# A change to a kernel

A Trainium2 kernel in raw Bass. Each change is traced through the code before it is run; then its result is given, and at the end why.

## The inputs

The reference program's inputs, by name, type and shape:

~~~text
L0_attn_x: float32 [16, 256, 128]
L0_attn_W_theta: float32 [32, 128]
L0_attn_W_phi: float32 [32, 128]
L0_attn_W_g: float32 [128, 128]
L0_ffn_w1_w: float32 [512, 128]
L0_ffn_w1_s: float32 [512]
L0_ffn_w2_w: float32 [512, 128]
L0_ffn_w2_s: float32 [512]
L0_ffn_h1_w: float32 [512, 512]
L0_ffn_h1_s: float32 [512]
L0_ffn_h2_w: float32 [512, 512]
L0_ffn_h2_s: float32 [512]
L0_ffn_w3_w: float32 [128, 512]
L0_ffn_w3_s: float32 [128]
L1_attn_W_Q: float32 [128, 128]
L1_attn_W_K: float32 [128, 128]
L1_attn_W_V: float32 [128, 128]
L1_attn_W_O: float32 [128, 128]
L1_ffn_Wr: float32 [8, 128]
L1_ffn_A: float32 [8, 64, 128]
L1_ffn_Bw: float32 [8, 128, 64]
~~~

## The kernel

This version passes the check below. Parts that the changes do not touch are left out, as marked.

~~~python
from contextlib import ExitStack
from dataclasses import dataclass, field
import numpy as np
import concourse.bass as bass
from concourse import mybir
F32 = mybir.dt.float32
F32R = mybir.dt.float32r
BF16 = mybir.dt.bfloat16
ALU = mybir.AluOpType
ACT = mybir.ActivationFunctionType
AX = mybir.AxisListType.X
NB = 16
S = 256
D = 128
HID = 512
NC = 8
TC = 512
NH = 16
DHEAD = 8
EPS = 1e-5
NEG = -1.0e30
SCALE = float(1.0 / np.sqrt(np.float32(DHEAD)))
PARTS = [(0, 1024), (1024, 3072), (3072, 5632)]
# ... lines 24 to 36 left out
    i: int = 0
    x: int = 0
    emptied: list = field(default_factory=list)
    emptied2: list = field(default_factory=list)
    given: object = None
    src: object = None
    at: dict = field(default_factory=dict)
    done: float = 0.0
TAKES = {
    "weights": [("V", 3.0)], "scan": [("A", 2.0)], "second_parts": [("V", 0.4)], "flag": [("P", 0.1), ("V", 0.1)],
    "mark": [("P", 1.0)], "stat": [("V", 2.1)], "power": [("G", 1.9)], "norm": [("V", 1.0), ("G", 1.8)], "norm_a": [("A", 1.6)],
    "xtf": [("P", 0.5), ("A", 0.6), ("V", 0.7)], "xta": [("P", 0.5), ("A", 0.6)], "xtp": [("P", 0.5), ("A", 0.6)],
    "up": [("P", 0.95)], "silu": [("A", 0.65)], "mul": [("V", 0.75)], "split": [("A", 0.6), ("V", 0.69)],
    "hid": [("P", 0.93)], "gelu": [("A", 0.65)], "down": [("P", 0.93)], "y": [("A", 0.6)],
    "back": [("P", 0.5), ("V", 0.75)], "theta": [("P", 1.0), ("A", 0.6)], "phi": [("P", 0.6), ("A", 0.45)],
    "pg": [("P", 0.5), ("A", 0.35)], "att0": [("P", 1.1), ("V", 0.7)],
    "logit": [("P", 0.6), ("V", 2.3)], "tanh": [("A", 0.25)], "gate": [("V", 0.4)], "scale": [("G", 3.4)],
    "mix": [("P", 2.3), ("V", 0.5)], "expert": [("P", 1.1), ("V", 0.7)], "qk": [("P", 1.0), ("V", 0.7)],
    "turned": [("G", 1.4)], "cast0": [("A", 0.62), ("S", 1.0), ("D", 6.0)], "rest0": [("G", 1.3)],
    "cast1": [("A", 0.62), ("S", 1.0), ("D", 6.0)], "rest1": [("G", 1.3), ("S", 1.0), ("D", 6.0)],
    "reloc": [("S", 2.0), ("D", 6.0)], "value": [("P", 1.0), ("A", 0.6)], "vexp": [("A", 0.4)],
    "ones": [("G", 3.0)],
    "pass1": [("P", 0.5), ("V", 0.95)], "peak": [("V", 0.6)],
    "max_out": [("P", 0.25), ("V", 0.3), ("S", 1.0), ("D", 2.6)],
    "pass2": [("P", 0.32), ("A", 0.7), ("G", 0.65)], "weigh": [("P", 0.95), ("A", 0.38)],
    "ot_out": [("S", 0.5), ("D", 5.0)], "vl_in": [("S", 0.9), ("D", 5.0)], "recip": [("V", 1.75)],
    "norm_out": [("G", 0.75)], "proj": [("P", 0.6), ("V", 0.45)], "store": [("S", 0.5)],
}
KINDS = {"up": "r", "hid": "r", "down": "r", "pass1": "h", "pass2": "h"}
TABLES = {"silu": "silu", "gelu": "gelu", "pass2": "exp"}
WAKE = 0.15
AHEAD = 0.0
KEPT = 4
QUEUED = 1.5
LEAD = 14
QUEUE = [(0, 0), (0, 1), (0, 2)] + [(p, c - 3 * p) for c in range(3, NC) for p in (0, 1)] + [(1, 5), (1, 6), (1, 7)]
class Ring:
    def __init__(self, ids):
        self.ids, self.i = list(ids), -1
        self.free = {k: [] for k in self.ids}
    def get(self, order):
        while True:
            for k in range(len(self.ids)):
                i = self.ids[(self.i + 1 + k) % len(self.ids)]
                free = self.free[i]
                if free is not None and order.left(free) <= order.clock["P"] + AHEAD:
                    self.i = self.ids.index(i)
                    self.free[i] = None
                    return i, free
            yield
class Order:
    def __init__(self):
        self.steps, self.count = [], {}
        self.clock = dict.fromkeys("PVAGS", 0.0)
# ... lines 91 to 93 left out
        self.gr = Ring(range(3))
# ... lines 95 to 101 left out
        self.bank = [[] for _ in range(6)]
# ... lines 103 to 108 left out
        self.first = None
        self.turn = {"prep": 0, "reloc": 0, "peaks": 0, "probs": 0}
        self.qfree = [None] * KEPT
        self.vfree = [None] * KEPT
        self.otfree = [[], []]
        self.vcfree = [[], []]
        self.hmfree = []
        self.pbfree = [[], [], [], []]
        self.outs = [0] * NC
        self.scaled = 0
        self.table = self.pe = ""
        self.lay()
    def put(self, name, **k):
        n = self.count.get(name, 0)
        self.count[name] = n + 1
        st = Step(name, n, **k)
        self.steps.append(st)
        src = list(st.src) if isinstance(st.src, (list, tuple)) else [st.src]
        if name in ("hid", "down"):
            src = src[st.x:st.x + 2]
        t = max([s.at["A"] if s.name in ("cast0", "cast1") else s.done for s in src if s is not None] + [self.left(st.emptied), 0.0 if name == "pass2" else self.left(st.emptied2)])
        for eng, us in TAKES[name]:
            if eng == "D":
                t += us
                continue
            if eng == "P":
                kind = KINDS.get(name, "f")
                us += 0.08 * (kind != self.pe)
                self.pe = kind
            if eng == "A" and name in TABLES:
                us += 1.3 * (TABLES[name] != self.table)
                self.table = TABLES[name]
            if eng == "A" and name == "tanh" and self.table == "silu":
                us += 1.3
                self.table = "gelu"
            s0 = max(t, self.clock[eng])
            self.note(eng, s0, s0 + us, name)
            st.at[eng] = self.clock[eng] = s0 + us
            t = st.at[eng] + WAKE
        st.done = t
        return st
    def note(self, eng, a, z, name):
        pass
    def left(self, steps):
        return max([s.at["A"] if s.name == "pass2" else s.at["P"] + 0.5 if s.name == "logit" else s.done
                    for s in steps or []] + [0.0])
    def add(self, prio, job):
        self.jobs.append((prio, len(self.steps), job))
    def run(self):
        while self.jobs:
            n = len(self.steps)
            self.jobs.sort(key=lambda j: (j[0]() if callable(j[0]) else j[0], j[1]))
            for j in list(self.jobs):
                if next(j[2], "end") == "end":
                    self.jobs.remove(j)
                if len(self.steps) > n:
                    break
            else:
                self.clock["P"] += 0.1
    def until(self, t):
        while self.clock["P"] + AHEAD < t:
            yield
    def single(self):
        while True:
            ok = [b for b in range(6) if self.bank[b] is not None and self.left(self.bank[b]) <= self.clock["P"] + AHEAD]
            if ok:
                b = min(ok, key=lambda b: self.left(self.bank[b]))
                free, self.bank[b] = self.bank[b], None
                return b, free
            yield
    def pair(self, eng):
        while True:
            for b in (4, 2, 0):
                if self.clock[eng] < self.clock["P"] + QUEUED and self.bank[b] is not None and self.bank[b + 1] is not None and self.left(self.bank[b] + self.bank[b + 1]) <= self.clock["P"] + AHEAD:
                    return b
            yield
    def layer_norm(self, kind, c, src):
        i, free = yield from self.lnr.get(self)
        st = self.put("stat", kind=kind, c=c, i=i, emptied=free, src=src)
        yield from self.until(st.done - 0.5)
        st = self.put("power", kind=kind, c=c, i=i, x=self.scaled, src=st)
        self.scaled += kind == "n"
        yield from self.until(st.done - 0.5)
        nm = self.put("norm_a" if kind == "n" else "norm", kind=kind, c=c, i=i, src=st)
        yield from self.until(nm.done)
        return i, nm
    def feed(self, s, box):
        p, c = box["ffn"]
        while p and c not in self.l0_done:
            yield
        i, nm = yield from self.layer_norm("f", c, None)
        b, free = yield from self.sr.get(self)
        xt = self.put("xtf", c=c, s=s, i=i, b=b, emptied=free, src=nm)
        self.lnr.free[i] = [xt]
        self.sr.free[b] = [xt]
        box["xt"] = xt
    def next_feed(self, s):
        if not self.queue:
            return None
        box = {"ffn": self.queue.pop(0)}
        self.add(1, self.feed(s, box))
        return box
    def stream(self, s):
        box = self.next_feed(s)
        while box:
            p, c = box["ffn"]
            first = (p, c) == QUEUE[0]
            while "xt" not in box:
                yield
            xt = box["xt"]
            yield from self.until(xt.done)
            parts, last = [], None
            for j in range(4):
                b, free = yield from self.single()
                b2, free2 = yield from self.single()
                mm = self.put("up", c=c, j=j, s=s, b=b, b2=b2, emptied=free, emptied2=free2, src=xt)
                g, gfree = yield from self.gr.get(self)
                si = self.put("silu", c=c, j=j, b=b, i=g, emptied=gfree, src=mm)
                h = self.put("mul", c=c, j=j, b=b2, i=g, src=si)
                self.bank[b], self.bank[b2] = [si], [h]
                if last is not None:
                    parts.append(self.put("split", c=c, j=j - 1, s=s, g=0, i=last.i, src=last))
                    self.gr.free[last.i] = [parts[-1]]
                last = h
                if first and j < 2:
                    self.put("weights", j=1 + j)
# ... lines 235 to 272 left out
    def ending(self, p, c, b, mm):
        _, free = yield from self.yr.get(self)
        y = self.put("y", c=c, b=b, src=mm, emptied=free)
        self.bank[b] = [y]
        yield from self.until(y.done)
        b, free = yield from self.sr.get(self)
        bk = self.put("back", c=c, b=b, emptied=free, src=y)
        self.sr.free[b] = [bk]
        self.yr.free[0] = [bk]
        self.add(2, self.first_moe(c, bk) if p else self.attn0(c, bk))
    def normed_T(self, kind, c, src):
        yield from self.until(src.done - 0.5)
        i, nm = yield from self.layer_norm(kind, c, src)
        x, xfree = yield from self.xtr.get(self)
        b, free = yield from self.sr.get(self)
        xt = self.put("xta", c=c, i=i, x=x, b=b, emptied=free, emptied2=xfree, src=nm)
        self.lnr.free[i] = [xt]
        self.sr.free[b] = [xt]
        yield from self.until(xt.done)
        return x, xt
    def attn0(self, c, src):
# ... lines 294 to 314 left out
        self.l0_done.add(c)
    def moe(self, c, src, kind):
        x, xt = yield from self.normed_T(kind, c, src)
        n, nfree = yield from self.moer.get(self)
# ... lines 319 to 327 left out
        _, gfree = yield from self.gar.get(self)
# ... lines 329 to 337 left out
        self.xtr.free[x] = [o]
        self.moer.free[n] = [o]
        self.sr.free[b] = [o]
        return o
    def first_moe(self, c, src):
        o = yield from self.moe(c, src, "m")
        yield from self.prepare(c, o)
    def prepare(self, c, src):
        sr = self.sr
        yield from self.until(src.done - 0.5)
        i, nm = yield from self.layer_norm("p", c, src)
        x, xfree = yield from self.xpr.get(self)
        b, free = yield from sr.get(self)
        xt = self.put("xtp", c=c, i=i, x=x, b=b, emptied=free, emptied2=xfree, src=nm)
        self.lnr.free[i] = [xt]
        sr.free[b] = [xt]
        yield from self.until(xt.done)
        while self.turn["prep"] != c:
            yield
        yield from self.rope.get(self)
        a = None
        for side in (1, 0):
            for n in range(2):
                if a is not None:
                    yield from self.until(a.at["G"] - 1.0)
                b, free = yield from sr.get(self)
                mm = self.put("qk", c=c, g=side, j=n, x=x, b=b, emptied=free, src=xt)
                sr.free[b] = [mm]
                yield
            a = self.put("turned", c=c, g=side, src=mm)
            for cast, rest in (("cast0", "rest0"), ("cast1", "rest1")):
                yield from self.until(a.done - 0.3)
                a = self.put(cast, c=c, g=side, src=a)
                a = self.put(rest, c=c, g=side, src=a)
        self.rope.free[0] = []
        self.turn["prep"] += 1
        b, free = yield from sr.get(self)
        va = self.put("value", c=c, x=x, b=b, emptied=free)
        sr.free[b] = [va]
        self.xpr.free[x] = [va]
        for h in range(2):
            self.add(6, self.attend(2 * c + h, a, va))
    def opening(self):
        for n in range(KEPT):
            m = 1 if n < 3 else 2
            while len(self.dead) < m:
                yield
            yield from self.until(self.dead[m - 1].done)
            self.qfree[n] = self.vfree[n] = [self.put("ones", i=n, x=m, src=self.dead[m - 1])]
    def attend(self, u, prep, va):
        while self.turn["reloc"] != u or self.qfree[u % KEPT] is None:
            yield
# ... lines 390 to 399 left out
    def lead(self):
        return 5.5 if self.count.get("pass1", 0) < self.count.get("pass2", 0) + LEAD else 6.5
    def peaks(self, u, rl):
        while self.turn["peaks"] != u:
            yield
        yield from self.until(rl.done)
        for i in range(8):
            k = yield from self.pair("V")
            p1 = self.put("pass1", u=u, g=i, src=rl, b=k, emptied=self.bank[k] + self.bank[k + 1])
            self.bank[k] = self.bank[k + 1] = [p1]
            yield
        self.turn["peaks"] += 1
        self.add(3.5, self.maxima(u, p1))
    def maxima(self, u, p1):
        yield from self.until(p1.done - 0.3)
        pk = self.put("peak", u=u, src=p1, emptied=self.hmfree)
        yield from self.until(pk.done)
        b, free = yield from self.sr.get(self)
        mx = self.put("max_out", u=u, b=b, emptied=free, src=pk)
        self.hmfree = [mx]
        self.sr.free[b] = [mx]
        yield from self.until(mx.done)
        self.add(6, self.probs(u, mx))
    def probs(self, u, mx):
# ... lines 424 to 446 left out
        self.add(5, self.fin(u, self.last_weigh))
    def weigh(self, u, g):
        b, free = yield from self.sr.get(self)
        w = self.put("weigh", u=u, g=g, b=b, emptied=free, emptied2=self.otfree[u % 2])
        self.sr.free[b] = [w]
        self.pbfree[2 * g % 4] = self.pbfree[2 * g % 4 + 1] = [w]
        self.last_weigh = w
# ... lines 454 to 464 left out
        on = self.put("norm_out", u=u, src=rc)
# ... lines 466 to 475 left out
    def lay(self):
        self.put("weights", j=0)
        self.add(3, self.stream(0))
        self.add(3, self.stream(1))
        self.add(4, self.opening())
        self.run()
class Once:
    def __init__(self, e, seen=None):
        self.e, self.seen = e, dict(seen or {})
    def wait_ge(self, sem, n):
        if n > 0 and self.seen.get(id(sem), 0) < n:
            self.e.wait_ge(sem, n)
            self.seen[id(sem)] = n
def build(nc, I, out):
    order = Order()
    with ExitStack() as ctx:
        def sb(name, shape, dt=F32):
            return ctx.enter_context(nc.sbuf_tensor(name, shape, dt))
        def sem(name):
            return ctx.enter_context(nc.semaphore(name))
        X = sb("X", [128, 32, D])
        IDN = sb("IDN", [128, 128])
        IDB = sb("IDB", [128, 128], BF16)
        IM = sb("IM", [128, 2, 128], BF16)
        MK = sb("MK", [128, 2, 2, 128], BF16)
        SC = sb("SC", [128, 17])
        TH = sb("TH", [128, 32])
        PG = sb("PG", [128, 160])
        WR = sb("WR", [128, 8])
        AE = sb("AE", [128, 4, 128])
        BT = sb("BT", [128, 4, 128])
        WQ = sb("WQ", [128, 5, 128])
        WO = sb("WO", [128, 128])
        TRI = sb("TRI", [128, 8, 8])
        COS = sb("COS", [128, S])
        SIN = sb("SIN", [128, S])
        MHALF = sb("MHALF", [128, 4])
        ST = sb("ST", [128, 3, 4, 6])
        MV = sb("MV", [128, 3, 4, 2])
        VE = sb("VE", [128, 3, 4])
        RS = sb("RS", [128, 3, 4])
        NR = sb("NR", [128, 3, 4])
        XN = sb("XN", [128, 3, 4, 128])
        XT = sb("XT", [128, 2, TC])
        LG = sb("LG", [128, 2, 2, 8])
        CP = sb("CP", [128, 2, 8, 8])
        CQ = sb("CQ", [128, 2, 8, 8])
        RK = sb("RK", [128, 2, 8])
        SM = sb("SM", [128, 4, 2, 8])
        MXS = sb("MXS", [128, 2])
        GS = sb("GS", [128, 2, 2, 4])
        GA = sb("GA", [128, 8, 128])
        WB = sb("WB", [128, 2, 2, 128])
        FL = sb("FL", [128, 3])
        FS = sb("FS", [128, 4])
        FI = sb("FI", [1, 1], mybir.dt.int32)
        Y = sb("Y", [128, TC])
        THT = sb("THT", [32, TC])
        PH = sb("PH", [128, 4, 160])
        MM = sb("MM", [32, 2, 128])
        XP = sb("XP", [128, 2, TC])
        RA = sb("RA", [128, 2, TC])
        MX = sb("MX", [128, 2, 3, NH])
        HM = sb("HM", [128, 2, 2, NH], BF16)
        MT = sb("MT", [32, 2, S], BF16)
        def staged(stack, name, shape, dt=F32):
            return stack.enter_context(nc.sbuf_tensor(name, shape, dt))
# ... lines 543 to 545 left out
        VS = sb("VS", [128, 32, 128])
        CB = sb("CB", [128, 2, 3, TC], BF16)
        first = ExitStack()
        XH, XL, PH_, PL_ = {}, {}, {}, {}
# ... lines 550 to 555 left out
        G = staged(first, "G", [128, 3, TC])
        WH = staged(first, "WH", [128, 5632], F32R)
        WL = staged(first, "WL", [128, 5632], F32R)
        first.close()
        QS, KS, VA = {}, {}, {}
# ... lines 561 to 564 left out
        PB = sb("PB", [128, 4, 3, 2, 128])
        OT = [sb(f"OT{n}", [128, 4, S]) for n in range(2)]
        VC = sb("VC", [128, 2, S])
        LC = sb("LC", [128, 2, S])
        PSA = ctx.enter_context(nc.psum_tensor("PSA", [128, 8, 512], F32))
        DQ = nc.dram_tensor("dq", [NB, 6, 2, 8, 8, S], BF16)
        DKK = nc.dram_tensor("dk", [NB, 6, 2, 8, 8, S], BF16)
        DO = nc.dram_tensor("do", [NB, 4, 32, 4, S], F32)
# ... lines 573 to 580 left out
        p_xtf, p_up, p_hid, p_down, p_back = (sem(n) for n in ("p_xtf", "p_up", "p_hid", "p_down", "p_back"))
        p_xta, p_theta, p_phi, p_pg, p_att0 = (sem(n) for n in ("p_xta", "p_theta", "p_phi", "p_pg", "p_att0"))
        p_logit, p_mix, p_expert, p_xtp, p_qk = (sem(n) for n in ("p_logit", "p_mix", "p_expert", "p_xtp", "p_qk"))
        p_value, p_max, p_pass1, p_pass2, p_weigh = (
            sem(n) for n in ("p_value", "p_max", "p_pass1", "p_pass2", "p_weigh"))
        p_proj, p_flag = sem("p_proj"), sem("p_flag")
        a_xh, a_silu, a_gelu, a_hi, a_y, a_wh = (sem(n) for n in ("a_xh", "a_silu", "a_gelu", "a_hi", "a_y", "a_wh"))
        a_xn, a_xt, a_theta, a_phi, a_pg, a_tanh = (
            sem(n) for n in ("a_xn", "a_xt", "a_theta", "a_phi", "a_pg", "a_tanh"))
        a_xp, a_value, a_vexp, a_prob, a_ot, a_scan, a_cast = (
            sem(n) for n in ("a_xp", "a_value", "a_vexp", "a_prob", "a_ot", "a_scan", "a_cast"))
        v_stat, v_xn, v_xl, v_h, v_lo, v_x = (sem(n) for n in ("v_stat", "v_xn", "v_xl", "v_h", "v_lo", "v_x"))
        v_wh, v_wl, v_sec, v_flag = (sem(n) for n in ("v_wh", "v_wl", "v_sec", "v_flag"))
        v_lg, v_rank, v_gs, v_wb = (sem(n) for n in ("v_lg", "v_rank", "v_gs", "v_wb"))
        v_turn, v_mx, v_peak, v_mt, v_rc = (sem(n) for n in ("v_turn", "v_mx", "v_peak", "v_mt", "v_rc"))
        g_c, g_rs, g_nr, g_xn, g_ones, g_ga, g_turn, g_rest, g_sel, g_on = (
            sem(n) for n in ("g_c", "g_rs", "g_nr", "g_xn", "g_ones", "g_ga", "g_turn", "g_rest", "g_sel", "g_on"))
        xin = I["x"].rearrange("b (c p) d -> p (b c) d", p=128)
        xout = out.rearrange("b (c p) d -> p (b c) d", p=128)
        n_w4 = 11 * 16
        n_dk = 6 * 16
        def bank(i):
            return PSA[:, i, :]
        def chunk(c):
            return X[:, 4 * c:4 * c + 4, :].rearrange("p a d -> p (a d)")
        def cut(t, k):
            return t[:, TC * k:TC * k + TC]
        nth_down, k = {}, 0
        for st in order.steps:
# ... lines 610 to 613 left out
        for st in order.steps:
# ... lines 615 to 618 left out
        def emptied(w, steps):
            for st in steps:
                m = st.n + 1
                if st.name == "xtf":
                    w.wait_ge(v_xl, m)
                elif st.name == "xta":
                    w.wait_ge(a_xt, m)
# ... lines 626 to 629 left out
                elif st.name == "mul":
                    w.wait_ge(v_h, m)
                elif st.name == "split":
                    w.wait_ge(v_lo, m)
                elif st.name == "y":
                    w.wait_ge(a_y, m)
                elif st.name in ("back", "att0", "expert", "proj"):
                    w.wait_ge(v_x, nth_x[id(st)])
                elif st.name == "flag":
                    w.wait_ge(v_flag, m)
# ... lines 640 to 663 left out
        def wh_done(w, part):
            if part == 0:
                w.wait_ge(v_wh, 1)
            else:
                w.wait_ge(a_wh, part)
        def ffns_dead(w, n):
            for st in order.dead[:n]:
                w.wait_ge(p_down, nth_down[id(st)])
        def tensor(e, w, steps, lo):
            def term(o, col, hi, low, part, first, last):
                e.matmul(o, WH[:, col:col + 128], hi, start=first, stop=False)
                if lo:
                    w.wait_ge(v_wl, part + 1)
                    e.matmul(o, WL[:, col:col + 128], hi, start=False, stop=False)
                return e.matmul(o, WH[:, col:col + 128], low, start=False, stop=last)
            for st in steps:
                n, c, b, u, g = st.n, st.c, st.b, st.u, st.g
                if st.name in ("xtf", "xta", "xtp"):
                    if st.src.name == "norm_a":
                        w.wait_ge(a_xn, st.src.n + 1)
                    else:
                        w.wait_ge(v_xn, st.src.n + 1)
                        w.wait_ge(g_xn, st.src.n + 1)
                    w.wait_ge(s_w[0], 32)
                    emptied(w, st.emptied)
                    for j in range(4):
                        t = e.transpose(PSA[:, b, 128 * j:128 * j + 128], XN[:, st.i, j, :], IDN[:, :])
                    t.then_inc({"xtf": p_xtf, "xta": p_xta, "xtp": p_xtp}[st.name], 1)
                elif st.name == "up":
                    j = st.j
                    w.wait_ge(v_xl, st.src.n + 1)
                    wh_done(w, 0)
                    emptied(w, st.emptied)
# ... lines 697 to 699 left out
                elif st.name == "hid":
                    H, L = PH_[st.s, "ab"[g]], PL_[st.s, "ab"[g]]
# ... lines 702 to 709 left out
                elif st.name == "down":
                    H, L = PH_[st.s, "a"], PL_[st.s, "a"]
# ... lines 712 to 766 left out
                elif st.name == "mix":
                    w.wait_ge(g_ga, 8 * st.src.n + 8)
                    emptied(w, st.emptied)
                    for h in range(2):
# ... lines 771 to 792 left out
                elif st.name == "pass1":
                    K, Q = KS[u % KEPT], QS[u % KEPT]
                    w.wait_ge(s_qs[u % KEPT], 64 * (u // KEPT + 1))
                    w.wait_ge(g_c, 4)
                    emptied(w, st.emptied)
                    for k in range(2):
# ... lines 799 to 809 left out
                elif st.name == "max_out":
                    w.wait_ge(v_peak, 3 * st.src.n + 3)
                    emptied(w, st.emptied)
                    T = PSA[0:32, b, 0:128].bitcast(BF16)
# ... lines 814 to 817 left out
                elif st.name == "pass2":
                    K, Q = KS[u % KEPT], QS[u % KEPT]
# ... lines 820 to 829 left out
                elif st.name == "weigh":
                    V = VA[u % KEPT]
                    w.wait_ge(g_sel, 8 * u + 2 * g + 2)
                    w.wait_ge(a_vexp, u + 1)
                    emptied(w, st.emptied)
                    for k in range(2):
                        for v in range(4):
                            P = PB[:, (2 * g + v // 2) % 4, :, v % 2, :]
# ... lines 838 to 840 left out
                elif st.name == "proj":
                    w.wait_ge(g_on, st.src.n + 1)
                    emptied(w, st.emptied)
                    for k in range(2):
# ... lines 845 to 847 left out
        def vector(e, w):
            for st in order.steps:
                n, c, b, i, u, g = st.n, st.c, st.b, st.i, st.u, st.g
                if st.name == "stat":
                    w.wait_ge(s_x[c], 16)
                    w.wait_ge(v_x, ages[id(st)])
                    for s in st.emptied:
                        w.wait_ge({"xtf": p_xtf, "xta": p_xta, "xtp": p_xtp}[s.name], s.n + 1)
                    for j in range(4):
                        t = e.bn_stats(ST[:, i, j, :], X[:, 4 * c + j, :])
                    t.then_inc(v_stat, 1)
                    w.wait_ge(v_stat, 3 * n + 1)
                    for j in range(4):
                        t = e.bn_aggr(MV[:, i, j, :], ST[:, i, j, :])
                    t.then_inc(v_stat, 1)
                    w.wait_ge(v_stat, 3 * n + 2)
                    e.tensor_scalar(VE[:, i, :], MV[:, i, :, 1], EPS, None, ALU.add).then_inc(v_stat, 1)
                elif st.name == "norm":
                    w.wait_ge(g_rs, st.src.n + 1)
                    for j in range(2, 4):
                        t = e.tensor_scalar(XN[:, i, j, :], X[:, 4 * c + j, :], MV[:, i, j, 0:1], RS[:, i, j:j + 1],
                                            ALU.subtract, ALU.mult)
                    t.then_inc(v_xn, 1)
                elif st.name == "xtf":
                    w.wait_ge(a_xh, n + 1)
                    e.tensor_tensor(XL[st.s][:, :], bank(b), XH[st.s][:, :], ALU.subtract).then_inc(v_xl, 1)
                elif st.name == "mul":
                    w.wait_ge(p_up, 2 * n + 2)
                    w.wait_ge(a_silu, n + 1)
                    w.wait_ge(s_w[0], 32)
                    e.scalar_tensor_tensor(out=G[:, i, :], in0=bank(b), scalar=SC[:, 4 + st.j:5 + st.j],
                                           in1=G[:, i, :], op0=ALU.mult, op1=ALU.mult).then_inc(v_h, 1)
                elif st.name == "split":
                    dst, h = "aba"[g], (G[:, i, :] if g == 0 else bank(b))
                    w.wait_ge(a_hi, n + 1)
                    e.tensor_tensor(cut(PL_[st.s, dst], st.j), h, cut(PH_[st.s, dst], st.j),
                                    ALU.subtract).then_inc(v_lo, 1)
                elif st.name == "back":
                    w.wait_ge(p_back, n + 1)
                    w.wait_ge(v_x, ages[id(st)])
                    e.scalar_tensor_tensor(out=chunk(c), in0=bank(b), scalar=0.5, in1=chunk(c), op0=ALU.mult,
                                           op1=ALU.add).then_inc(v_x, 1)
                elif st.name in ("att0", "expert"):
                    w.wait_ge({"att0": p_att0, "expert": p_expert}[st.name], n + 1)
                    w.wait_ge(v_x, ages[id(st)])
                    e.tensor_tensor(chunk(c), bank(b), chunk(c), ALU.add).then_inc(v_x, 1)
                elif st.name == "proj":
                    w.wait_ge(p_proj, n + 1)
                    w.wait_ge(v_x, ages[id(st)])
                    half = X[:, 2 * u:2 * u + 2, :].rearrange("p a d -> p (a d)")
                    e.tensor_tensor(half, PSA[:, b, 0:256], half, ALU.add).then_inc(v_x, 1)
                elif st.name == "weights":
                    a, z = PARTS[st.j]
# ... lines 901 to 913 left out
                elif st.name == "logit":
                    L = LG[:, i, :, :]
# ... lines 916 to 927 left out
                    before = TRI[:, :, :].rearrange("p (o i) j -> p o i j", o=1).to_broadcast([128, 2, 8, 8])
                    e.tensor_tensor(CQ[:, :, :, :], CQ[:, :, :, :], before, ALU.mult).then_inc(v_rank, 1)
                    w.wait_ge(v_rank, 8 * n + 2)
                    e.tensor_tensor(CP[:, :, :, :], CP[:, :, :, :], CQ[:, :, :, :], ALU.add).then_inc(v_rank, 1)
                    w.wait_ge(v_rank, 8 * n + 3)
                    e.tensor_reduce(RK[:, :, :], CP[:, :, :, :], AX, ALU.add).then_inc(v_rank, 1)
                    w.wait_ge(v_rank, 8 * n + 4)
                    e.tensor_scalar(SM[:, 2, :, :], RK[:, :, :], 2.0, 0.25, ALU.is_lt, ALU.mult).then_inc(v_rank, 1)
                    w.wait_ge(v_rank, 8 * n + 5)
                    e.scalar_tensor_tensor(out=SM[:, 0, :, :], in0=L, scalar=2.0, in1=SM[:, 2, :, :], op0=ALU.mult,
                                           op1=ALU.mult).then_inc(v_rank, 1)
                    w.wait_ge(v_rank, 8 * n + 6)
                    e.tensor_reduce(MXS[:, :], SM[:, 0, :, :], AX, ALU.add).then_inc(v_rank, 1)
# ... lines 941 to 944 left out
                elif st.name == "gate":
                    w.wait_ge(a_tanh, st.src.n + 1)
                    for p in range(2):
                        R = slice(64 * p, 64 * p + 64)
                        e.scalar_tensor_tensor(
                            out=GS[R, i, :, :], in0=SM[R, 1, :, :].rearrange("p h (c t) -> p h c t", t=2)[:, :, :, p],
                            scalar=1.0, in1=SM[R, 2, :, :].rearrange("p h (c t) -> p h c t", t=2)[:, :, :, p],
                            op0=ALU.add, op1=ALU.mult).then_inc(v_gs, 1)
                elif st.name == "mix":
                    w.wait_ge(p_mix, n + 1)
# ... lines 955 to 959 left out
                elif st.name == "qk":
                    w.wait_ge(p_qk, n + 1)
                    w.wait_ge(s_w[4], n_w4)
                    w.wait_ge(g_rest, 2 * (n // 2))
                    T = (COS, SIN)[st.j][:, :].rearrange("p (o s) -> p o s", o=1).to_broadcast([128, 2, S])
                    e.tensor_tensor(RA[:, st.j, :].rearrange("p (h s) -> p h s", h=2),
                                    bank(b).rearrange("p (h s) -> p h s", h=2), T, ALU.mult).then_inc(v_turn, 1)
                elif st.name == "pass1":
                    w.wait_ge(p_pass1, n + 1)
# ... lines 969 to 971 left out
                elif st.name == "peak":
                    M = MX[:, u % 2, :, :]
# ... lines 974 to 977 left out
                    w.wait_ge(v_peak, 3 * n + 1)
                    e.tensor_scalar(HM[:, :, 0, :], M[:, 0:2, :], -1.0, None, ALU.mult).then_inc(v_peak, 1)
                    w.wait_ge(v_peak, 3 * n + 2)
                    e.scalar_tensor_tensor(out=HM[:, :, 1, :], in0=M[:, 0:2, :], scalar=-1.0, in1=HM[:, :, 0, :],
                                           op0=ALU.mult, op1=ALU.subtract).then_inc(v_peak, 1)
                elif st.name == "max_out":
                    w.wait_ge(p_max, n + 1)
                    if u >= 2:
                        w.wait_ge(s_m[(u - 2) % KEPT], 32 * ((u - 2) // KEPT + 1))
                    e.tensor_copy(MT[:, u % 2, :], PSA[0:32, b, 0:128].bitcast(BF16)).then_inc(v_mt, 1)
                elif st.name == "recip":
                    w.wait_ge(s_vl[u % 2], 32 * (u // 2 + 1))
                    e.reciprocal(LC[:, u % 2, :], LC[:, u % 2, :]).then_inc(v_rc, 1)
        def scalar(e, w):
            for st in order.steps:
                n, c, b, i, u, g = st.n, st.c, st.b, st.i, st.u, st.g
                if st.name == "norm_a":
                    w.wait_ge(g_nr, 2 * n + 2)
                    for j in range(4):
                        t = e.activation(XN[:, i, j, :], X[:, 4 * c + j, :], ACT.Identity, bias=NR[:, i, j:j + 1],
                                         scale=RS[:, i, j:j + 1])
                    t.then_inc(a_xn, 1)
                elif st.name == "xtf":
                    w.wait_ge(p_xtf, n + 1)
                    e.activation(XH[st.s][:, :], bank(b), ACT.Copy).then_inc(a_xh, 1)
                elif st.name == "silu":
                    w.wait_ge(p_up, 2 * n + 1)
                    w.wait_ge(s_w[0], 32)
                    for s in st.emptied:
                        w.wait_ge(v_lo, s.n + 1)
                    e.activation(G[:, i, :], bank(b), ACT.Silu, scale=SC[:, st.j:st.j + 1]).then_inc(a_silu, 1)
                elif st.name == "gelu":
                    w.wait_ge(p_hid, n + 1)
                    k = 8 + 4 * g + st.j
                    e.activation(bank(b), bank(b), ACT.Gelu, scale=SC[:, k:k + 1]).then_inc(a_gelu, 1)
                elif st.name == "split":
                    dst = "aba"[g]
                    if g == 0:
                        w.wait_ge(v_h, st.src.n + 1)
                    else:
                        w.wait_ge(a_gelu, st.src.n + 1)
                    e.activation(cut(PH_[st.s, dst], st.j), G[:, i, :] if g == 0 else bank(b), ACT.Copy).then_inc(a_hi, 1)
                elif st.name == "y":
                    w.wait_ge(p_down, nth_down[id(st.src)])
                    w.wait_ge(p_back, n)
                    e.activation(Y[:, :], bank(b), ACT.Copy, scale=SC[:, 16:17]).then_inc(a_y, 1)
                elif st.name == "weights" and st.j:
                    a, z = PARTS[st.j]
# ... lines 1026 to 1032 left out
                elif st.name == "xta":
                    w.wait_ge(p_xta, n + 1)
                    for s in st.emptied2:
                        w.wait_ge({"phi": p_phi, "expert": p_expert}[s.name], s.n + 1)
                    e.activation(XT[:, st.x, :], bank(b), ACT.Copy).then_inc(a_xt, 1)
                elif st.name == "theta":
# ... lines 1039 to 1046 left out
                elif st.name == "pg":
                    w.wait_ge(p_pg, n + 1)
                    e.activation(MM[:, :, :].rearrange("p a d -> p (a d)"), PSA[0:32, b, 0:256], ACT.Copy,
                                 scale=float(1.0 / np.sqrt(128.0))).then_inc(a_pg, 1)
                elif st.name == "tanh":
                    w.wait_ge(v_rank, 8 * st.src.n + 8)
# ... lines 1053 to 1058 left out
                elif st.name in ("cast0", "cast1"):
                    k = 2 * n + (1 if st.name == "cast0" else 2)
                    if st.name == "cast0":
                        w.wait_ge(g_turn, n + 1)
                        w.wait_ge(s_dk[(c - 1) % 2][g], n_dk * ((c + 1) // 2))
                    else:
                        w.wait_ge(g_rest, 2 * n + 1)
                    e.activation(CB[:, g, k - 2 * n - 1, :], RA[:, 0, :], ACT.Copy).then_inc(a_cast, 1)
                elif st.name == "value":
# ... lines 1068 to 1071 left out
                elif st.name == "vexp":
                    w.wait_ge(a_value, st.src.n + 1)
                    w.wait_ge(g_ones, min(u, KEPT - 1) + 1)
                    for s in st.emptied:
                        if s.name == "weigh":
# ... lines 1077 to 1080 left out
                elif st.name == "pass2":
# ... lines 1082 to 1085 left out
                    e.activation(PB[:, n % 4, :, :, :].rearrange("p t l q -> p l t q"),
                                 PSA[:, b:b + 2, 0:384].rearrange("p l (t q) -> p l t q", t=3), ACT.Exp,
                                 scale=SCALE).then_inc(a_prob, 1)
                elif st.name == "weigh":
                    w.wait_ge(p_weigh, n + 1)
# ... lines 1091 to 1094 left out
        def gpsimd(e, w):
            e.memset(FS[:, 3:4], 1.0).then_inc(g_c, 1)
            e.memset(MHALF[:, :], -0.5).then_inc(g_c, 1)
            for st in order.steps:
                n, c, i, u, g = st.n, st.c, st.i, st.u, st.g
                if st.name == "power":
                    w.wait_ge(g_c, 2)
                    w.wait_ge(v_stat, 3 * st.src.n + 3)
                    e.tensor_tensor(RS[:, i, :], VE[:, i, :], MHALF[:, :], ALU.pow).then_inc(g_rs, 1)
                    if st.kind == "n":
                        w.wait_ge(g_rs, n + 1)
                        e.tensor_tensor(NR[:, i, :], MV[:, i, :, 0], RS[:, i, :], ALU.mult).then_inc(g_nr, 1)
                        w.wait_ge(g_nr, 2 * st.x + 1)
                        e.tensor_scalar(NR[:, i, :], NR[:, i, :], -1.0, 1.0, ALU.mult, ALU.mult).then_inc(g_nr, 1)
                elif st.name == "norm":
                    w.wait_ge(g_rs, st.src.n + 1)
                    for j in range(2):
                        t = e.tensor_scalar(XN[:, i, j, :], X[:, 4 * c + j, :], MV[:, i, j, 0:1], RS[:, i, j:j + 1],
                                            ALU.subtract, ALU.mult)
                    t.then_inc(g_xn, 1)
                elif st.name == "mark":
                    w.wait_ge(s_w[0], 32)
                    e.tensor_copy(IDB[:, :], IDN[:, :])
                    w.wait_ge(s_w[4], n_w4)
                    e.tensor_copy(IM[:, :, :].rearrange("p a q -> p (a q)"),
                                  GA[:, 0:2, :].rearrange("p a q -> p (a q)")).then_inc(g_c, 1)
                    for k in range(2):
                        t = e.tensor_copy(MK[:, :, k, :], GA[:, 2:4, :])
                    t.then_inc(g_c, 1)
                elif st.name == "ones":
                    ffns_dead(w, st.x)
                    e.memset(KS[i][:, :, :], 1.0)
                    e.memset(VA[i][:, :, :, :], 1.0).then_inc(g_ones, 1)
                elif st.name == "scale":
                    w.wait_ge(v_gs, 2 * n + 2)
                    w.wait_ge(g_c, 4)
                    for s in st.emptied:
                        w.wait_ge(p_mix, s.n + 1)
                    for h in range(2):
                        for k in range(4):
                            e.tensor_scalar(GA[:, 4 * h + k, :], AE[:, k, :], GS[:, i, h, k:k + 1], 1.0, ALU.mult,
                                            ALU.mult).then_inc(g_ga, 1)
                elif st.name == "turned":
                    w.wait_ge(v_turn, 2 * n + 2)
                    e.tensor_tensor(RA[:, 0, :], RA[:, 0, :], RA[:, 1, :], ALU.add).then_inc(g_turn, 1)
                elif st.name == "rest0":
                    w.wait_ge(a_cast, 2 * n + 1)
                    e.tensor_tensor(RA[:, 0, :], RA[:, 0, :], CB[:, g, 0, :], ALU.subtract).then_inc(g_rest, 1)
                elif st.name == "rest1":
                    w.wait_ge(a_cast, 2 * n + 2)
                    e.tensor_tensor(CB[:, g, 2, :], RA[:, 0, :], CB[:, g, 1, :], ALU.subtract).then_inc(g_rest, 1)
                elif st.name == "pass2":
                    P = PB[:, n % 4, 0:2, :, :].rearrange("p t l q -> p (t l) q")
                    w.wait_ge(a_prob, n + 1)
                    e.affine_select(out=P, in_=P, compare_op=ALU.is_ge, fill=0.0, base=0,
                                    pattern=[[0, 4], [1, 128]], channel_multiplier=-1).then_inc(g_sel, 1)
                elif st.name == "norm_out":
                    w.wait_ge(v_rc, st.src.n + 1)
                    e.tensor_tensor(VC[:, u % 2, :], VC[:, u % 2, :], LC[:, u % 2, :], ALU.mult).then_inc(g_on, 1)
        def sync(e, w):
            e.dma_start(X[:, 0:4, :], xin[:, 0:4, :]).then_inc(s_x[0], 16)
# ... lines 1156 to 1170 left out
            def spread(st, part):
                for h in range(2):
                    to = (DQ, DKK)[st.g][2 * st.c + h, places[st.g][part]].rearrange("t l w g s -> (l w g) t s")
                    m = to.shape[1]
                    e.dma_start(to, CB[:, st.g, part, S * h:S * h + S].rearrange("p (o s) -> p o s", o=1).to_broadcast(
                        [128, m, S])).then_inc(s_dk[st.c % 2][st.g], 16)
            for st in order.steps:
# ... lines 1178 to 1184 left out
                elif st.name == "rest1":
                    w.wait_ge(g_rest, 2 * n + 2)
                    spread(st, 2)
                elif st.name == "reloc":
                    for side in range(2):
                        w.wait_ge(s_dk[c % 2][side], n_dk * (c // 2 + 1))
                    w.wait_ge(g_ones, min(u, KEPT - 1) + 1)
                    for s in st.emptied:
                        if s.name == "pass2":
# ... lines 1194 to 1218 left out
        split = next(i for i, st in enumerate(order.steps) if st.name == "mark")
        @block.sync
        def _(e):
            sync(e, Once(e))
        @block.tensor
        def _(e):
            w = Once(e)
            tensor(e, w, order.steps[:split], True)
            w.wait_ge(v_flag, 1)
            some = e.value_load(FI[0:1, 0:1], min_val=0, max_val=128)
            with e.If(some > 0):
                tensor(e, Once(e, w.seen), order.steps[split:], True)
            with e.Else():
                tensor(e, Once(e, w.seen), order.steps[split:], False)
        @block.vector
        def _(e):
            vector(e, Once(e))
        @block.scalar
        def _(e):
            scalar(e, Once(e))
        @block.gpsimd
        def _(e):
            gpsimd(e, Once(e))
def kernel(**inputs):
# ... lines 1243 to 1245 left out
    T = lambda a: np.ascontiguousarray(a.T)
    def rows(a):
        return np.ascontiguousarray(a.reshape(-1, 128, a.shape[1]).transpose(1, 0, 2).reshape(128, -1))
# ... lines 1249 to 1265 left out
    both = lambda a: np.concatenate([a[rows2].transpose(1, 0, 2)] * 2, axis=0)
# ... lines 1267 to 1277 left out
    I = {k: nc.dram_tensor(f"in_{k}", v.shape, mybir.dt.from_np(v.dtype), kind="ExternalInput").ap()
         for k, v in arrays.items()}
    out = nc.dram_tensor("out_0", (NB, S, D), F32, kind="ExternalOutput").ap()
# ... lines 1281 to 1284 left out
~~~

## The check

Each version is built for the chip and then run in the instruction-level simulator with its race detector on. The run must end, and the outputs must be finite and agree with the reference within bounds. A version can fail by a data race, a semaphore race, a deadlock, NaN or inf, wrong values, a read of memory that it has not written, or a refusal by the build. The simulator fills memory that was never written with NaN and refuses most reads of bytes that still belong to an earlier tile.

## Change 1, to the kernel above

~~~diff
--- before.py
+++ after.py
@@ -43,24 +43,23 @@
     at: dict = field(default_factory=dict)
     done: float = 0.0
 TAKES = {
-    "weights": [("V", 3.0)], "scan": [("A", 2.0)], "second_parts": [("V", 0.4)], "flag": [("P", 0.1), ("V", 0.1)],
-    "mark": [("P", 1.0)], "stat": [("V", 2.1)], "power": [("G", 1.9)], "norm": [("V", 1.0), ("G", 1.8)], "norm_a": [("A", 1.6)],
-    "xtf": [("P", 0.5), ("A", 0.6), ("V", 0.7)], "xta": [("P", 0.5), ("A", 0.6)], "xtp": [("P", 0.5), ("A", 0.6)],
-    "up": [("P", 0.95)], "silu": [("A", 0.65)], "mul": [("V", 0.75)], "split": [("A", 0.6), ("V", 0.69)],
-    "hid": [("P", 0.93)], "gelu": [("A", 0.65)], "down": [("P", 0.93)], "y": [("A", 0.6)],
-    "back": [("P", 0.5), ("V", 0.75)], "theta": [("P", 1.0), ("A", 0.6)], "phi": [("P", 0.6), ("A", 0.45)],
-    "pg": [("P", 0.5), ("A", 0.35)], "att0": [("P", 1.1), ("V", 0.7)],
-    "logit": [("P", 0.6), ("V", 2.3)], "tanh": [("A", 0.25)], "gate": [("V", 0.4)], "scale": [("G", 3.4)],
-    "mix": [("P", 2.3), ("V", 0.5)], "expert": [("P", 1.1), ("V", 0.7)], "qk": [("P", 1.0), ("V", 0.7)],
-    "turned": [("G", 1.4)], "cast0": [("A", 0.62), ("S", 1.0), ("D", 6.0)], "rest0": [("G", 1.3)],
-    "cast1": [("A", 0.62), ("S", 1.0), ("D", 6.0)], "rest1": [("G", 1.3), ("S", 1.0), ("D", 6.0)],
-    "reloc": [("S", 2.0), ("D", 6.0)], "value": [("P", 1.0), ("A", 0.6)], "vexp": [("A", 0.4)],
-    "ones": [("G", 3.0)],
-    "pass1": [("P", 0.5), ("V", 0.95)], "peak": [("V", 0.6)],
-    "max_out": [("P", 0.25), ("V", 0.3), ("S", 1.0), ("D", 2.6)],
-    "pass2": [("P", 0.32), ("A", 0.7), ("G", 0.65)], "weigh": [("P", 0.95), ("A", 0.38)],
-    "ot_out": [("S", 0.5), ("D", 5.0)], "vl_in": [("S", 0.9), ("D", 5.0)], "recip": [("V", 1.75)],
-    "norm_out": [("G", 0.75)], "proj": [("P", 0.6), ("V", 0.45)], "store": [("S", 0.5)],
+    "weights": [("V", 3.0)], "scan": [("A", 2.0)], "second_parts": [("V", 0.6)], "flag": [("P", 0.1), ("V", 0.1)],
+    "mark": [("P", 1.0)], "stat": [("V", 1.35)], "power": [("G", 1.15)], "scaled": [("V", 0.1)], "norm": [("V", 0.52), ("G", 1.56)], "norm_a": [("A", 1.55)],
+    "xtf": [("P", 0.5), ("A", 0.5), ("V", 0.6)], "xta": [("P", 0.5), ("A", 0.5)], "xtp": [("P", 0.5), ("A", 0.5)],
+    "up": [("P", 0.97)], "silu": [("A", 0.57)], "mul": [("V", 0.66)], "split": [("A", 0.51), ("V", 0.6)],
+    "hid": [("P", 0.96)], "gelu": [("A", 0.69)], "down": [("P", 0.96)], "y": [("A", 0.57)],
+    "back": [("P", 0.45), ("V", 0.6)], "theta": [("P", 0.98), ("A", 0.48)], "phi": [("P", 0.51), ("A", 0.35)],
+    "pg": [("P", 1.0), ("A", 0.3)], "att0": [("P", 1.07), ("V", 0.6)],
+    "logit": [("P", 0.6), ("V", 2.2)], "tanh": [("A", 0.12)], "gate": [("V", 0.4)], "scale": [("G", 2.8)],
+    "mix": [("P", 2.2), ("V", 0.4)], "expert": [("P", 1.05), ("V", 0.6)], "qk": [("P", 0.95), ("V", 0.6)],
+    "turned": [("G", 1.25)], "cast0": [("A", 0.53), ("S", 1.0), ("D", 4.0)], "rest0": [("G", 1.15)],
+    "cast1": [("A", 0.53), ("S", 1.0), ("D", 4.0)], "rest1": [("G", 1.15), ("S", 1.0), ("D", 4.0)],
+    "reloc": [("S", 2.0), ("D", 6.0)], "value": [("P", 1.1), ("A", 0.52)], "vexp": [("A", 0.31)],
+    "ones": [("G", 2.7)], "pass1": [("P", 0.52), ("V", 0.86)], "peak": [("V", 0.6)],
+    "max_out": [("P", 0.22), ("V", 0.2), ("S", 1.0), ("D", 2.6)],
+    "pass2": [("P", 0.28), ("A", 0.69), ("G", 0.6)], "weigh": [("P", 0.88), ("A", 0.28)],
+    "ot_out": [("S", 0.5), ("D", 6.0)], "vl_in": [("S", 0.9), ("D", 4.0)], "recip": [("V", 1.67)],
+    "norm_out": [("G", 0.7)], "proj": [("P", 0.72), ("V", 0.34)], "store": [("S", 0.5)],
 }
 KINDS = {"up": "r", "hid": "r", "down": "r", "pass1": "h", "pass2": "h"}
 TABLES = {"silu": "silu", "gelu": "gelu", "pass2": "exp"}
@@ -115,7 +114,6 @@
         self.hmfree = []
         self.pbfree = [[], [], [], []]
         self.outs = [0] * NC
-        self.scaled = 0
         self.table = self.pe = ""
         self.lay()
     def put(self, name, **k):
@@ -165,6 +163,7 @@
                     break
             else:
                 self.clock["P"] += 0.1
+                assert self.clock["P"] < 1e4, "no job can go on"
     def until(self, t):
         while self.clock["P"] + AHEAD < t:
             yield
@@ -186,9 +185,10 @@
         i, free = yield from self.lnr.get(self)
         st = self.put("stat", kind=kind, c=c, i=i, emptied=free, src=src)
         yield from self.until(st.done - 0.5)
-        st = self.put("power", kind=kind, c=c, i=i, x=self.scaled, src=st)
-        self.scaled += kind == "n"
-        yield from self.until(st.done - 0.5)
+        st = self.put("power", kind=kind, c=c, i=i, src=st)
+        yield from self.until(st.done - 0.3)
+        if kind == "n":
+            st = self.put("scaled", c=c, i=i, src=st)
         nm = self.put("norm_a" if kind == "n" else "norm", kind=kind, c=c, i=i, src=st)
         yield from self.until(nm.done)
         return i, nm
@@ -344,6 +344,8 @@
         yield from self.prepare(c, o)
     def prepare(self, c, src):
         sr = self.sr
+        while self.turn["prep"] != c:
+            yield
         yield from self.until(src.done - 0.5)
         i, nm = yield from self.layer_norm("p", c, src)
         x, xfree = yield from self.xpr.get(self)
@@ -352,8 +354,6 @@
         self.lnr.free[i] = [xt]
         sr.free[b] = [xt]
         yield from self.until(xt.done)
-        while self.turn["prep"] != c:
-            yield
         yield from self.rope.get(self)
         a = None
         for side in (1, 0):
@@ -365,12 +365,12 @@
                 sr.free[b] = [mm]
                 yield
             a = self.put("turned", c=c, g=side, src=mm)
+            self.turn["prep"] += side == 0
             for cast, rest in (("cast0", "rest0"), ("cast1", "rest1")):
                 yield from self.until(a.done - 0.3)
                 a = self.put(cast, c=c, g=side, src=a)
                 a = self.put(rest, c=c, g=side, src=a)
         self.rope.free[0] = []
-        self.turn["prep"] += 1
         b, free = yield from sr.get(self)
         va = self.put("value", c=c, x=x, b=b, emptied=free)
         sr.free[b] = [va]
@@ -589,12 +589,13 @@
             sem(n) for n in ("a_xn", "a_xt", "a_theta", "a_phi", "a_pg", "a_tanh"))
         a_xp, a_value, a_vexp, a_prob, a_ot, a_scan, a_cast = (
             sem(n) for n in ("a_xp", "a_value", "a_vexp", "a_prob", "a_ot", "a_scan", "a_cast"))
-        v_stat, v_xn, v_xl, v_h, v_lo, v_x = (sem(n) for n in ("v_stat", "v_xn", "v_xl", "v_h", "v_lo", "v_x"))
+        v_stat, v_nr, v_xn, v_xl, v_h, v_lo, v_x = (
+            sem(n) for n in ("v_stat", "v_nr", "v_xn", "v_xl", "v_h", "v_lo", "v_x"))
         v_wh, v_wl, v_sec, v_flag = (sem(n) for n in ("v_wh", "v_wl", "v_sec", "v_flag"))
         v_lg, v_rank, v_gs, v_wb = (sem(n) for n in ("v_lg", "v_rank", "v_gs", "v_wb"))
         v_turn, v_mx, v_peak, v_mt, v_rc = (sem(n) for n in ("v_turn", "v_mx", "v_peak", "v_mt", "v_rc"))
-        g_c, g_rs, g_nr, g_xn, g_ones, g_ga, g_turn, g_rest, g_sel, g_on = (
-            sem(n) for n in ("g_c", "g_rs", "g_nr", "g_xn", "g_ones", "g_ga", "g_turn", "g_rest", "g_sel", "g_on"))
+        g_c, g_rs, g_xn, g_ones, g_ga, g_turn, g_rest, g_sel, g_on = (
+            sem(n) for n in ("g_c", "g_rs", "g_xn", "g_ones", "g_ga", "g_turn", "g_rest", "g_sel", "g_on"))
         xin = I["x"].rearrange("b (c p) d -> p (b c) d", p=128)
         xout = out.rearrange("b (c p) d -> p (b c) d", p=128)
         n_w4 = 11 * 16
@@ -862,6 +863,10 @@
                     t.then_inc(v_stat, 1)
                     w.wait_ge(v_stat, 3 * n + 2)
                     e.tensor_scalar(VE[:, i, :], MV[:, i, :, 1], EPS, None, ALU.add).then_inc(v_stat, 1)
+                elif st.name == "scaled":
+                    w.wait_ge(g_rs, st.src.n + 1)
+                    e.scalar_tensor_tensor(out=NR[:, i, :], in0=MV[:, i, :, 0], scalar=-1.0, in1=RS[:, i, :],
+                                           op0=ALU.mult, op1=ALU.mult).then_inc(v_nr, 1)
                 elif st.name == "norm":
                     w.wait_ge(g_rs, st.src.n + 1)
                     for j in range(2, 4):
@@ -992,7 +997,7 @@
             for st in order.steps:
                 n, c, b, i, u, g = st.n, st.c, st.b, st.i, st.u, st.g
                 if st.name == "norm_a":
-                    w.wait_ge(g_nr, 2 * n + 2)
+                    w.wait_ge(v_nr, st.src.n + 1)
                     for j in range(4):
                         t = e.activation(XN[:, i, j, :], X[:, 4 * c + j, :], ACT.Identity, bias=NR[:, i, j:j + 1],
                                          scale=RS[:, i, j:j + 1])
@@ -1101,11 +1106,6 @@
                     w.wait_ge(g_c, 2)
                     w.wait_ge(v_stat, 3 * st.src.n + 3)
                     e.tensor_tensor(RS[:, i, :], VE[:, i, :], MHALF[:, :], ALU.pow).then_inc(g_rs, 1)
-                    if st.kind == "n":
-                        w.wait_ge(g_rs, n + 1)
-                        e.tensor_tensor(NR[:, i, :], MV[:, i, :, 0], RS[:, i, :], ALU.mult).then_inc(g_nr, 1)
-                        w.wait_ge(g_nr, 2 * st.x + 1)
-                        e.tensor_scalar(NR[:, i, :], NR[:, i, :], -1.0, 1.0, ALU.mult, ALU.mult).then_inc(g_nr, 1)
                 elif st.name == "norm":
                     w.wait_ge(g_rs, st.src.n + 1)
                     for j in range(2):
~~~

### Trace

**1. The hunks, in order.**
- `TAKES`: new cost numbers and one new entry, `"scaled": [("V", 0.1)]`. This alters the order of `order.steps` and hence slots and PSUM banks.
- `__init__`: drops `self.scaled`.
- `run`: adds `assert self.clock["P"] < 1e4`.
- `layer_norm`: drops `x=self.scaled`, waits until `st.done - 0.3`, and for kind "n" inserts a step `scaled`.
- `prepare`: the wait on `turn["prep"]` moves ahead of `layer_norm`; the increment moves to just after the `turned` of side 0.
- Semaphores: `v_nr` appears, `g_nr` goes.
- `vector`: new branch writing `NR[:, i, :]` from `MV` and `RS`.
- `scalar`: `norm_a` waits `v_nr` instead of `g_nr`.
- `gpsimd`: two NR instructions and their waits go.

**2. Is the new Vector operand set legal?** The instruction is `e.scalar_tensor_tensor(out=NR[:, i, :], in0=MV[:, i, :, 0], scalar=-1.0, in1=RS[:, i, :], ...)`. `MV[:, i, :, 0]` is [128, 4] with step 2, while `RS[:, i, :]` and `NR[:, i, :]` are [128, 4]. All are F32 in SBUF and start at partition 0. The Trainium skill, "VectorE: DVE Perf Modes", names as the hang case two SBUF inputs in different quadrants; here both are in quadrant 0. The value is (mean · -1) · rs, equal to the removed pair's product up to nothing but sign placement. `Identity` with `scale=RS`, `bias=NR` gives (x - mean) · rs. The operands are legal and the arithmetic holds.

**3. Are the inputs of `scaled` complete?** MV is written by `bn_aggr` on Vector. The last instruction of `stat` stands after `w.wait_ge(v_stat, 3 * n + 2)`, so that write has completed before `scaled` is reached. RS is written by `power` with `.then_inc(g_rs, 1)` once per power step. First trip: power n = 0 makes g_rs 1, and a `scaled` whose src is that power waits 1. For a power of n = 7 the wait is 8. `src=st` still names the power step when `scaled` is put, so `st.src.n + 1` is its own count. Same-engine completion is needed only for MV, and the explicit wait supplies it.

**4. Does `norm_a` see RS and NR?** `st` is rebound to the `scaled` step, so `st.src` of `norm_a` is `scaled`. v_nr rises once per `scaled`: first 1, then 2, and so on, in Vector program order. `w.wait_ge(v_nr, st.src.n + 1)` therefore names exactly its increment. RS was visible to Vector through g_rs before that increment, so Scalar has it transitively. X: `stat` waited `s_x[c]` and `v_x`, and `scaled` follows it on Vector. For kinds other than "n" `scaled` is absent and `norm` still has the power as src, matching its `g_rs` waits.

**5. Can slot reuse overtake a reader?** Take slot 0 used by a kind "n" norm, then reused three norms later. The new `stat` waits the old occupant's transpose, `w.wait_ge({"xtf": p_xtf, ...}[s.name], s.n + 1)`. That transpose waited `a_xn`, which waited `v_nr`. So the old reads of MV and RS by `scaled`, of NR and RS by `norm_a`, and of VE by `power` are all complete. The next `power` waits for `v_stat`, so it cannot write RS earlier; the next `scaled` follows it. The removed Gpsimd waits guarded only NR's own two instructions, which are gone. This closes on the `stat` wait.

**6. Does a name dangle?** The removed `st.x` for power was read only in the removed block and `self.scaled` only in `layer_norm`. `g_nr` has no printed use left. `put` looks up `TAKES["scaled"]`, which exists. Consumers tagged by name, such as `if st.src.name == "norm_a"` in `tensor`, look at the norm step and are unaffected. The lines that fill `ages` and `nth_x` are left out; `scaled` writes no X and increments no `v_x`.

**7. Can two chunks be inside rope together?** The increment now comes before the last two casts of side 0. Suppose chunk 0 has just put `turned` for side 0: turn is 1 and chunk 1 may run norm and `xtp`. It then meets `yield from self.rope.get(self)`. Chunk 0 releases with `self.rope.free[0] = []` only after its last `rest1`. `Ring.get` yields while the entry is None. Thus chunk 1's first `qk` is placed after chunk 0's last `rest1`. Chunk 2 can be admitted only after chunk 1's side-0 `turned`, when chunk 1 holds rope, so at most one chunk waits there. A middle trip (3 to 4) behaves alike; chunk 7 has no successor.

**8. Do the rope counts stay right?** Chunk 0 has qk n = 0..3, turned 0, 1, rests 0, 1. Chunk 1 starts with qk n = 4 and waits g_rest ≥ 2·(4//2) = 4, which is both sides of chunk 0 finished, so RA is free. `turned` n = 2 waits v_turn 6; its four earlier increments are chunk 0's. `cast0` n = 2 waits g_turn 3 and, with c = 1, `s_dk[0][g]` at 96·1, so chunk 0's stores from CB have landed. Chunk 2 waits `s_dk[1][g]` at 96·(3//2) = 96. For chunk 7 it is `s_dk[0][g]` at 96·4 = 384. Chunks keep their order, so no count is met by another chunk's increments.

**9. XP and `value`.** `value` of chunk 0 may be put after chunk 1's `xtp`. Chunk 1 takes the other slot, as `xpr.free[x]` of chunk 0 stays None until `[va]` is stored. Chunk 2 can wait for `xpr` with a `lnr` slot held, but chunk 0's `value` needs only `sr`, so it moves on. The wait lines of `xtp` for `emptied2` are left out. Chunk 0's `qk` matmuls on the same Tensor queue already consumed the same XP slot.

**10. Can the planner stall, or the assert fire?** Moving the turn wait ahead of `layer_norm` makes a waiting chunk hold no `lnr`, `xpr` or `sr` slot, so less is held than before. The clock limit is 10000 µs; steps cost 0.1 to 3 µs, and idle rounds add 0.1 only until resources clear. The whole job list is eight chunks and 16 heads, a long way under the limit.

**11. Can the new costs cause a deadlock or race?** Costs feed only the planner. Each engine walks the one list, and the printed waits point at earlier steps: `scaled` waits on a preceding `power`, which waits on a preceding `stat`. Banks carry `emptied` lists into actual waits, for example `emptied(w, st.emptied)` at `up` and `xtf`. SM has no slot index, so logit/gate interleaving matters, and the lines of `moe` that put them are left out. The overlay of QS, KS and VA on FFN memory is guarded by `ffns_dead` in `ones`; its layout lines are also left out. Neither is altered by a printed hunk beyond order.

**12. Weighing.** No printed line leads to a fault. The riskiest new access is the Vector write of `NR[:, i, :]` with its cross-engine reads, closed by `w.wait_ge(g_rs, st.src.n + 1)` before it, `w.wait_ge(v_nr, st.src.n + 1)` after it and the transpose wait in `stat`. The early release of the prep turn is closed by `self.rope.free[0]`. What remains is a schedule-dependent assumption in lines left out. The forecast is that the version passes.

Verdict before the run: it passes the check (chance of passing: 86 in 100).

### Result

The version failed with a data race.

~~~text
PsumBankConflict: PSUM bank conflict (core 0): Activation READ(PSA) and the earlier PE WRITE(PSA) both use PSUM bank 3, partitions 0-31, and nothing orders them: the earlier instruction is PE instruction #366 and engine Activation is only synchronized with PE instructions through #362.
Prior Instruction I-6778 :  PE Matmult out=[dt.float32@PSA_set+1536:[[4096, 128], [1, 512]]] in=[dt.float32r@XL1_set:[[512, 128], [1, 512]], dt.float32r@WH_set+256:[[5632, 128], [1, 128]]] start_tensor_calc=False stop_tensor_calc=True tile_size=(128, 128) tile_position=(0, 0)  update:S[p_up]++1
Current Instruction I-14229 : ACT Activation wait:S[v_lo]>=38 out=[dt.float32@G_set+1024:[[1536, 128], [1, 512]]] in=[dt.float32@PSA_set+1536:[[4096, 128], [1, 512]], 0, dt.float32@SC_set+2:[[17, 128], [1, 1]], 0] func=ActivationFunctionType.Silu  update:S[a_silu]++1
~~~

## Trying a fix

The message's Activation reads bank 3 for stream 1, j = 2 (`XL1`, `WH_set+256`, `SC_set+2`), while the `up` matmul that filled it, PE #366, is unordered; Activation knows PE only through #362. `silu` waits `p_up` at `2 * n + 1` with its own n, and `mul` at `2 * n + 2`. In `stream`, `gr.get` can yield between `up` and `silu`. If stream 0 puts `up` k and finds no G slot, stream 1 puts `up` k + 1, which advances `clock["P"]`, and may take the slot in the same call. Its `silu` is number k, waits 2k + 1 and needs 2k + 3. The changed numbers in `TAKES` likely produced this order. The waits must count the source `up`. Forcing the planner's order would only hide the wrong count.

~~~diff
--- before.py
+++ after.py
@@ -878,5 +878,5 @@
                     e.tensor_tensor(XL[st.s][:, :], bank(b), XH[st.s][:, :], ALU.subtract).then_inc(v_xl, 1)
                 elif st.name == "mul":
-                    w.wait_ge(p_up, 2 * n + 2)
+                    w.wait_ge(p_up, 2 * st.src.src.n + 2)
                     w.wait_ge(a_silu, n + 1)
                     w.wait_ge(s_w[0], 32)
@@ -1007,5 +1007,5 @@
                     e.activation(XH[st.s][:, :], bank(b), ACT.Copy).then_inc(a_xh, 1)
                 elif st.name == "silu":
-                    w.wait_ge(p_up, 2 * n + 1)
+                    w.wait_ge(p_up, 2 * st.src.n + 1)
                     w.wait_ge(s_w[0], 32)
                     for s in st.emptied:
~~~

`silu` has `src=mm` and `mul` has `src=si`, so the new counts name the two increments of the right `up` in either order. That `up` precedes both in the list, so no wait points forward; `silu` and `mul` are put together, so `a_silu` still matches. `Once` may skip a smaller later wait, safely. The risk is a similar slip at `scale`, which counts `v_gs` by its own n, or at `gelu`, whose put lines are left out. Chance of passing: 83 in 100.

The patched version passed the check.

The pass bears out the count as the fault, and the patch cures it: no order is added beyond each `up` and its readers, and nothing of the change is given up. "would only hide the wrong count" is too strong: with no `yield` between `up` and `silu`, the counts would pair too. The remarks on `scale` and `gelu` rest on left-out lines. The patched version was not run on a chip.

## Why change 1 failed

The code's own count decides: a wait on a shared counter must name the producer's number, and the consumer's own number serves only while both are put in one order. Nothing printed of the passing kernel enforces that; its planned order evidently kept the pairs. Which of the new `TAKES` numbers or altered steps tipped it is not run.

A chip could give wrong results, depending on timing: the PSUM page of the Trainium skill has such collisions raise an error and return wrong data, and the Silu could also read stale values.

The trace in hindsight. Step 11 went wrong: "Costs feed only the planner. Each engine walks the one list, and the printed waits point at earlier steps". The quoted words hold, but a wait on an earlier step need not be a wait on the right one: the step assumed that any order the planner emits keeps each count tied to its producer. It looked at bank `emptied` lists and not at `w.wait_ge(p_up, 2 * n + 1)`, which used the silu's own `n`, unlike `w.wait_ge(v_h, st.src.n + 1)` in `split`. The patched version counts by `st.src.n` there, and by `st.src.src.n` in `mul`.

Setting that wait beside `stream`, where a `yield from` stands between the puts, and counting `Ring(range(3))` against two streams that can each hold `last` while asking for another slot, would have shown the crossing. The changed `TAKES` made the order the thing to test.

Step 10 is also loose: "steps cost 0.1 to 3 µs" overlooks the `D` entries of 4.0 and 6.0. Its "16 heads" is wrong as well: the 16 `attend` jobs, numbered `2 * c + h`, are the batch entries (`NB`), not the heads. Step 12 repeats the error of step 11: "No printed line leads to a fault" is false, since the `gr.get` and the own-number waits on `p_up` are all printed. The `NR` and rope steps (2 to 5, 7 and 8) meet no contradiction in the runs.

To carry over. When a change alters planner costs or step order, check every semaphore wait that uses the consumer's own number: count by the producer's number, or let no `yield` stand between the puts of producer and consumer unless something else keeps their order. Otherwise another coroutine can cross the counts.
